# A change to a kernel

A Trainium2 kernel in Tile for eight cores. Each change is traced through the code before it is run; then its result is given, and at the end why.

## The inputs

From the reference program:

~~~python
kernel_name = 'mk_early_fusion_d1_tok_img1024_r4_79979d'
~~~

The reference program's inputs, by name, type and shape, before any split over the cores:

~~~text
x: bfloat16 [16, 3, 96, 96]
txt: bfloat16 [16, 77, 256]
L0_tok_W: bfloat16 [768, 256]
L0_tok_b: bfloat16 [256]
L0_tok_cls_token: bfloat16 [1, 1, 256]
L0_tok_pos_embedding: bfloat16 [1, 37, 256]
L0_tok_gamma: bfloat16 [256]
L0_tok_beta: bfloat16 [256]
L0_attn_W_dq: bfloat16 [128, 256]
L0_attn_W_uq: bfloat16 [256, 128]
L0_attn_W_dkv: bfloat16 [128, 256]
L0_attn_W_uk: bfloat16 [256, 128]
L0_attn_W_uv: bfloat16 [256, 128]
L0_attn_W_o: bfloat16 [256, 256]
L0_ffn_w_gate: bfloat16 [1024, 256]
L0_ffn_w_up: bfloat16 [1024, 256]
L0_ffn_w_down: bfloat16 [256, 1024]
~~~

## The kernel

This version passes the check below.

~~~python
from contextlib import ExitStack
import ml_dtypes
import numpy as np
import concourse.bass as bass
import concourse.tile as tile
from concourse import mybir
from concourse.libnrt import (
    PhysicalAddress,
    get_dma_mask_from_physical,
    logical_to_physical_core_id,
)
F32 = mybir.dt.float32
BF = mybir.dt.bfloat16
HF = mybir.dt.float16
ALU = mybir.AluOpType
ACT = mybir.ActivationFunctionType
AX = mybir.AxisListType
T = 114
E = 256
NH = 16
MAGIC = 1536.0
GROUPS = [list(range(8))]
CORE8 = ("core_a", "core_b", "hbm")
def input_shard_spec():
    return {
        "x": (CORE8, None, None, None),
        "txt": (CORE8, None, None),
        "L0_ffn_w_gate": (CORE8, None),
        "L0_ffn_w_up": (CORE8, None),
        "L0_ffn_w_down": (None, CORE8),
    }
NC_ = 128 + 5 * T
def _positions():
    p0 = np.arange(T)
    p1 = p0.copy()
    p1[:64] = np.arange(64) + 37
    p1[64:101] = np.arange(37)
    return p1, p0
def _consts():
    c = np.zeros((128, NC_), np.float32)
    c[:, :128] = np.eye(128)
    for b, pos in enumerate(_positions()):
        ok = pos[None, :] <= pos[:, None]
        m = np.where(ok, 0.0, -1e30)
        o = 128 + T + 2 * T * b
        c[:T, o : o + T] = m
        c[:T, o + T : o + 2 * T] = m.T
    o = 128
    for i in range(36):
        for r in (1 + i, 65 + i):
            c[i + 1, o + r] = 1
            c[37, o + r] = 1
    for r in (0, 64):
        c[0, o + r] = 1
        c[38, o + r] = 1
    return c.astype(ml_dtypes.bfloat16)
def kernel(tc, ins, outs):
    nc = tc.nc
    out = outs[0]
    W = ins["L0_tok_W"]
    cst_dram = nc.inline_tensor(_consts(), name="cst")
    ET = mybir.EngineType
    with (
        ExitStack() as stack,
        tc.sbuf_pool(name="sb", bufs=1) as sb,
        tc.psum_pool(name="pa", bufs=1) as pa,
    ):
        S = [pa.tile([128, 512], F32, name="S%d" % i) for i in range(4)]
        Q = [pa.tile([128, 512], F32, name="Q%d" % i) for i in range(2)]
        G = [pa.tile([128, 512], F32, name="G%d" % i) for i in range(2)]
        def st_(shape, dt, name):
            return sb.tile(shape, dt, name=name)
        def mm(out, lhsT, rhs, start=True, stop=True):
            nc.tensor.matmul(out, lhsT, rhs, start=start, stop=stop, skip_group_check=True)
        manual = stack.enter_context(ExitStack())
        manual.enter_context(tc.manual_schedule(engines={ET.PE, ET.Activation, ET.DVE, ET.Pool, ET.SP}))
        warm = st_([128, 512], BF, "warm")
        nc.vector.memset(warm[:], 0.0)
        xr = st_([72, 768], BF, "xr")
        nc.sync.dma_start(out=xr[:], in_=ins["x"].rearrange("b c (r p) w -> (b c r) (p w)", p=8))
        cst = st_([128, NC_], BF, "cst")
        nc.scalar.dma_start(out=cst[:, 0 : 128 + T], in_=cst_dram[:, 0 : 128 + T])
        wt = st_([128, 6, E], BF, "wt")
        Wv = W.rearrange("(n q) e -> q n e", q=128)
        nc.sync.dma_start(out=wt[:, 0:3, :], in_=Wv[:, 0:3, :])
        nc.sync.dma_start(out=wt[:, 3:6, :], in_=Wv[:, 3:6, :])
        pbc = st_([39, E], BF, "pbc")
        nc.scalar.dma_start(out=pbc[0:37, :], in_=ins["L0_tok_pos_embedding"][0, :, :])
        nc.gpsimd.dma_start(out=pbc[37:38, :], in_=ins["L0_tok_b"][:].unsqueeze(0))
        nc.gpsimd.dma_start(out=pbc[38:39, :], in_=ins["L0_tok_cls_token"][0, :, :])
        gam = st_([T, E], BF, "gam")
        nc.gpsimd.dma_start(out=gam[:], in_=ins["L0_tok_gamma"][:].partition_broadcast(T))
        tx = st_([T, 2, E], BF, "tx")
        beta = ins["L0_tok_beta"][:]
        txt = ins["txt"]
        fw = st_([128, 3, E], BF, "fw")
        nc.gpsimd.dma_start(out=tx[64:101, 0, :], in_=beta.partition_broadcast(37))
        nc.gpsimd.dma_start(out=fw[:, 0, :], in_=ins["L0_ffn_w_gate"][:, :])
        nc.gpsimd.dma_start(out=tx[0:37, 1, :], in_=beta.partition_broadcast(37))
        nc.gpsimd.dma_start(out=fw[:, 1, :], in_=ins["L0_ffn_w_up"][:, :])
        nc.gpsimd.dma_start(
            out=fw[:, 2, :].rearrange("p (a i) -> p a i", a=2),
            in_=ins["L0_ffn_w_down"].rearrange("(a p) i -> p a i", p=128),
        )
        wuq = st_([128, 2, 128], BF, "wuq")
        nc.sync.dma_start(out=wuq[:], in_=ins["L0_attn_W_uq"].rearrange("(a p) l -> p a l", p=128))
        wdq = st_([128, E], BF, "wdq")
        nc.sync.dma_start(out=wdq[:], in_=ins["L0_attn_W_dq"][:, :])
        nc.scalar.dma_start(out=tx[0:64, 0, :], in_=txt[1, 0:64, :])
        nc.scalar.dma_start(out=tx[37:T, 1, :], in_=txt[0, :, :])
        nc.sync.dma_start(out=tx[101:T, 0, :], in_=txt[1, 64:77, :])
        wuk = st_([128, 2, 128], BF, "wuk")
        nc.sync.dma_start(out=wuk[:], in_=ins["L0_attn_W_uk"].rearrange("(a p) l -> p a l", p=128))
        wdkv = st_([128, E], BF, "wdkv")
        nc.sync.dma_start(out=wdkv[:], in_=ins["L0_attn_W_dkv"][:, :])
        wo = st_([128, 2, E], BF, "wo")
        nc.sync.dma_start(out=wo[:], in_=ins["L0_attn_W_o"].rearrange("(a p) j -> p a j", p=128))
        nc.sync.dma_start(out=cst[:, 128 + T :], in_=cst_dram[:, 128 + T :])
        wuv = st_([128, 2, 128], BF, "wuv")
        nc.gpsimd.dma_start(out=wuv[:], in_=ins["L0_attn_W_uv"].rearrange("(a p) l -> p a l", p=128))
        nc.scalar.preload_act_table_set("natural_log_exp_and_others")
        ident = cst[:, 0:128]
        sel = cst[0:39, 128 : 128 + T]
        o = 128 + T
        maskq = [cst[0:T, o + 2 * T * b : o + 2 * T * b + T] for b in range(2)]
        maskt = [cst[0:T, o + 2 * T * b + T : o + 2 * T * b + 2 * T] for b in range(2)]
        eps = st_([128, 1], F32, "eps")
        nc.vector.memset(eps[:], 1e-5)
        neghalf = st_([128, 1], F32, "neghalf")
        nc.vector.memset(neghalf[:], -0.5)
        onesf = st_([128, 128], F32, "onesf")
        nc.vector.memset(onesf[:], 1.0)
        mq = st_([128, 2, NH, 32], HF, "mq")
        mk = st_([128, 2, NH, 32], HF, "mk")
        xT = st_([128, 12, 37], BF, "xT")
        nc.vector.memset(xT[:, :, 0:1], 0.0)
        nc.vector.memset(mq[:], 0.0)
        nc.vector.memset(mk[:], 0.0)
        negm = [st_([T, NH, 32], BF, "negm%d" % b) for b in range(2)]
        va = [st_([T, NH, 17], HF, "va%d" % b) for b in range(2)]
        for b in range(2):
            nc.vector.memset(negm[b][:], 0.0)
            nc.vector.memset(va[b][:, :, 16:17], 1.0)
        tall = st_([128, 8, 3], F32, "tall")
        wall = [st_([128, 8, E], BF, "wall%d" % t) for t in range(3)]
        oall = st_([T, 8, E], BF, "oall")
        onear = st_([T, 4, E], BF, "onear")
        ofar = st_([T, 8, E], BF, "ofar")
        own = (oall, onear)
        cc = stack.enter_context(
            tc.collective(replica_groups=GROUPS, shared_outs=[t[:] for t in (tall, *wall, oall, onear, ofar)], sems=7)
        )
        fill = Q[0]
        def fillers(n, cols=512):
            for _ in range(n):
                mm(fill[:, 0:cols], warm[:, 0:128], warm[:, 0:cols])
        def fillers2(n, bank):
            for _ in range(n):
                mm(bank[:], warm[:, 0:128], warm[:])
        fillers(5)
        xr2 = st_([72, 6, 8, 16], BF, "xr2")
        nc.vector.tensor_copy(out=xr2[:], in_=xr[:].rearrange("q (p v s) -> q v p s", p=8, v=6))
        for v in range(6):
            mm(
                S[v // 3][:, 72 * (v % 3) : 72 * (v % 3) + 72], xr2[:, v].rearrange("q p s -> q (p s)"),
                ident[0:72, 0:72].rearrange("p (r h) -> p h r", h=2),
            )
        fillers(1)
        for k in range(2):
            nc.vector.tensor_copy(
                out=xT[:, :, 1:].rearrange("p q (r v) -> p q r v", v=6)[:, :, :, 3 * k : 3 * k + 3],
                in_=S[k][:, 0:216].rearrange("p (v q r) -> p q r v", v=3, r=6),
            )
        mm(S[2][0:T, 0:E], sel, pbc[:], True, False)
        for n in range(6):
            c, hf = n // 2, n % 2
            for b in range(2):
                mm(
                    S[2][64 * b : 64 * b + 37, 0:E], xT[:, 6 * hf + 3 * b + c, :],
                    wt[:, n, :], False, n == 5,
                )
        bsel = st_([T, 2], F32, "bsel")
        for b in range(2):
            nc.vector.tensor_reduce(
                out=bsel[:, b : b + 1], in_=ident[0:T, 64 - 64 * b : 101 - 64 * b], axis=AX.X, op=ALU.add
            )
        nc.vector.tensor_scalar(
            out=bsel[:], in0=bsel[:], scalar1=1e4, scalar2=1e4, op0=ALU.mult, op1=ALU.subtract
        )
        kone = st_([128, 1], F32, "kone")
        nc.vector.tensor_reduce(
            out=kone[:], in_=ident.rearrange("p (i r) -> p i r", r=32)[:, :, 16:17], axis=AX.XY, op=ALU.add
        )
        identh = st_([128, 128], HF, "identh")
        nc.vector.tensor_copy(out=identh[:], in_=ident)
        part = st_([128, 3], F32, "part")
        def absum(i):
            nc.vector.tensor_reduce(
                out=part[:, i : i + 1], in_=fw[:, i, :], axis=AX.X, op=ALU.add, apply_absolute_value=True
            )
        absum(0)
        wuqT = st_([128, E], BF, "wuqT")
        pu_ = G[0]
        for a in range(2):
            mm(pu_[:, 128 * a : 128 * a + 128], wuq[:, a, :], ident)
        nc.scalar.copy(out=wuqT[:], in_=pu_[:, 0:E])
        fillers(1)
        pB = G[1]
        mqT = st_([128, 2, E], HF, "mqT")
        for jb in range(2):
            mm(pB[:, 256 * jb : 256 * jb + 256], wuqT[:, 128 * jb : 128 * jb + 128], wdq[:])
        pA = G[0]
        for cb in range(2):
            mm(pA[:, 256 * cb : 256 * cb + 256], wdq[:, 128 * cb : 128 * cb + 128], wuqT[:])
        wT = st_([128, 3, E], BF, "wT")
        pfw = Q[1]
        def fw_t(i):
            for a in range(2):
                mm(
                    pfw[:, 256 * (i % 2) + 128 * a : 256 * (i % 2) + 128 * a + 128],
                    fw[:, i, 128 * a : 128 * a + 128], ident,
                )
        fillers(1)
        fw_t(0)
        fw_t(1)
        fillers(1)
        h = st_([T, 2, E], F32, "h")
        st0 = st_([T, 6], F32, "st0")
        nc.vector.bn_stats(out=st0[:], in_=S[2][0:T, 0:E])
        mv0 = st_([T, 2], F32, "mv0")
        nc.vector.bn_aggr(out=mv0[:], in_=st0[:])
        t0 = st_([T, E], F32, "t0")
        nc.vector.scalar_tensor_tensor(
            out=t0[:], in0=S[2][0:T, 0:E], scalar=mv0[:, 0:1], in1=gam[:], op0=ALU.subtract, op1=ALU.mult
        )
        rb = st_([T, 2], F32, "rb")
        ln0 = st_([T, 1], F32, "ln0")
        nc.scalar.activation(out=ln0[:], in_=mv0[:, 1:2], func=ACT.Ln, bias=eps[0:T, :])
        def rstd0(b):
            nc.scalar.activation(
                out=rb[:, b : b + 1], in_=ln0[:], func=ACT.Exp, scale=-0.5, bias=bsel[:, b : b + 1]
            )
        rstd0(0)
        nc.scalar.copy(out=mqT[:].rearrange("p k e -> p (k e)"), in_=pB[:])
        rstd0(1)
        x1 = [st_([T, E], HF, "x1%d" % b) for b in range(2)]
        m1 = [st_([T, 2], F32, "m1%d" % b) for b in range(2)]
        s1 = [st_([T, 6], F32, "s1%d" % b) for b in range(2)]
        r1, ln1 = [None, None], [None, None]
        x1T = [st_([128, 2, T], HF, "x1T%d" % b) for b in range(2)]
        def blend(b):
            nc.vector.scalar_tensor_tensor(
                out=h[:, b, :], in0=t0[:], scalar=rb[:, b : b + 1], in1=tx[:, b, :], op0=ALU.mult, op1=ALU.add
            )
        def stats(b):
            nc.vector.bn_stats(out=s1[b][:], in_=h[:, b, :])
            nc.vector.bn_aggr(out=m1[b][:], in_=s1[b][:])
        def rstd1(b):
            ln1[b] = st_([T, 1], F32, "ln1%d" % b)
            r1[b] = st_([T, 1], F32, "r1%d" % b)
            nc.scalar.activation(out=ln1[b][:], in_=m1[b][:, 1:2], func=ACT.Ln, bias=eps[0:T, :])
        def rstd1_exp(b):
            nc.scalar.activation(out=r1[b][:], in_=ln1[b][:], func=ACT.Exp, scale=-0.5)
        def normed(b):
            nc.vector.tensor_scalar(
                out=x1[b][:], in0=h[:, b, :], scalar1=m1[b][:, 0:1], scalar2=r1[b][:], op0=ALU.subtract, op1=ALU.mult
            )
        def x1t(b):
            px = (S[0], G[1])[b]
            for a in range(2):
                mm(px[:, a * T : a * T + T], x1[b][:, 128 * a : 128 * a + 128], identh[0:T, 0:T])
            return px
        def x1_evac(b, px):
            eng = (nc.vector.tensor_copy, nc.scalar.copy)[b]
            eng(out=x1T[b][:].rearrange("p a t -> p (a t)"), in_=px[:, 0 : 2 * T])
        woT = st_([128, 2, E], BF, "woT")
        keffT = st_([128, E], HF, "keffT")
        for kc in range(2):
            for a in range(2):
                mm(
                    S[0][:, 256 * kc + 128 * a : 256 * kc + 128 * a + 128],
                    wo[:, a, 128 * kc : 128 * kc + 128], ident,
                )
        for jb in range(2):
            mm(S[3][:, 0:E], wuk[:, jb, :], mqT[:, jb, :], jb == 0, jb == 1)
        nc.scalar.copy(out=woT[:].rearrange("p k e -> p (k e)"), in_=S[0][:])
        blend(0)
        stats(0)
        rstd1(0)
        rstd1_exp(0)
        nc.scalar.copy(out=keffT[:], in_=S[3][:, 0:E])
        nc.scalar.mul(out=mq[:, :, :, 0:16], in_=pA[:].rearrange("p (k h d) -> p k h d", k=2, d=16), mul=0.25)
        absum(1)
        absum(2)
        def mask(i, m):
            mask_bank(S[i], m)
        def mask_bank(bank, m):
            mm(bank[0:T, 0 : 4 * T], ident[0:T, 0:T], m.unsqueeze(1).to_broadcast([T, 4, T]), True, False)
        mask(1, maskq[0])
        veff = st_([128, E], HF, "veff")
        mv = st_([128, 2, E], HF, "mv")
        for jb in range(2):
            mm(Q[0][:, 0:E], wuv[:, jb, :], woT[:, jb, :], jb == 0, jb == 1)
        normed(0)
        px0 = x1t(0)
        nc.scalar.copy(out=veff[:], in_=Q[0][:, 0:E])
        pD = G[1]
        for cb in range(2):
            mm(pD[:, 256 * cb : 256 * cb + 256], wdkv[:, 128 * cb : 128 * cb + 128], keffT[:])
        mm(S[3][:, 0:3], onesf[:], part[:])
        nc.scalar.copy(out=mk[:, :, :, 0:16], in_=pD[:].rearrange("p (k h d) -> p k h d", k=2, d=16))
        tot = st_([128, 3], F32, "tot")
        nc.scalar.copy(out=tot[:], in_=S[3][:, 0:3])
        inc = cc.remote_dma_broadcast_einops(tall[:], tot[:], remote_sem=cc.sems[0], repeat="R p f -> S p R f")
        cc.wait_inc(cc.sems[0], inc, acquire=[tall[:]])
        for cb in range(2):
            mm(S[2][:, 256 * cb : 256 * cb + 256], wdkv[:, 128 * cb : 128 * cb + 128], veff[:])
        blend(1)
        x1_evac(0, px0)
        qT = [st_([128, 4 * T], HF, "qT%d" % b) for b in range(2)]
        q2 = [st_([128, 4 * T], HF, "q2%d" % b) for b in range(2)]
        kT = [st_([128, 4 * T], HF, "kT%d" % b) for b in range(2)]
        pq, pk = Q, G
        def project(b, m, p):
            for c in range(4):
                for kc in range(2):
                    mm(
                        p[:, c * T : c * T + T], m[:, kc, 4 * c : 4 * c + 4, :].rearrange("p h d -> p (h d)"),
                        x1T[b][:, kc, :], c == 0 and kc == 0, kc == 1,
                    )
        def q_evac(b):
            nc.scalar.copy(out=qT[b][:], in_=pq[b][:, 0 : 4 * T])
        def k_evac(b):
            o, i = kT[b][:], pk[b][:, 0 : 4 * T]
            if b == 0:
                nc.vector.tensor_scalar(out=o, in0=i, scalar1=kone[:], scalar2=None, op0=ALU.add)
            else:
                nc.scalar.activation(out=o, in_=i, func=ACT.Identity, bias=kone[:])
        pv = (G[0], Q[0])
        def vv(b):
            for kc in range(2):
                mm(pv[b][0:T, 0:E], x1T[b][:, kc, :], mv[:, kc, :], kc == 0, kc == 1)
        def va_evac(b):
            nc.scalar.copy(
                out=va[b][:, :, 0:16], in_=pv[b][0:T, 0:E].rearrange("p (h d) -> p h d", d=16)
            )
        def scores(banks, lhs, rhs):
            for c in range(4):
                ct = slice(c * T, c * T + T)
                for i, bank in banks:
                    r = slice(32 * i, 32 * i + 32)
                    mm(bank[0:T, ct], lhs[r, ct], rhs[r, ct], False, c == 3)
        def row_max(b, i, bank):
            nc.vector.tensor_reduce(
                out=negm[b][:].rearrange("p (c i) r -> p c i r", i=4)[:, :, i, 16],
                in_=bank[0:T, 0 : 4 * T].rearrange("p (c k) -> p c k", c=4),
                axis=AX.X, op=ALU.max, negate=True,
            )
        def sub_max(b):
            for c in range(4):
                mm(
                    pq[b][:, c * T : c * T + T], negm[b][:, 4 * c : 4 * c + 4, :].rearrange("p h r -> p (h r)"),
                    ident[0:T, 0:T], False, True,
                )
            (nc.scalar.copy, nc.vector.tensor_copy)[b](out=q2[b][:], in_=pq[b][:, 0 : 4 * T])
        ex = [st_([T, 4, 4 * T], BF, "ex%d" % b) for b in range(2)]
        py = (G[0], Q[1])
        def expo(b, i, bank):
            nc.scalar.activation(out=ex[b][:, i, :], in_=bank[0:T, 0 : 4 * T], func=ACT.Exp)
        def pvmm(b, ii):
            for i in ii:
                for c in range(4):
                    hh = 4 * c + i
                    mm(py[b][0:T, 17 * hh : 17 * hh + 17], ex[b][:, i, c * T : c * T + T], va[b][:, hh, :])
        def weight_stats():
            nc.gpsimd.tensor_tensor(out=ws4[:], in0=tall[:, 0:4, :], in1=tall[:, 4:8, :], op=ALU.add)
            nc.gpsimd.tensor_tensor(out=ws2[:], in0=ws4[:, 0:2, :], in1=ws4[:, 2:4, :], op=ALU.add)
            nc.gpsimd.tensor_tensor(out=wmean[:], in0=ws2[:, 0, :], in1=ws2[:, 1, :], op=ALU.add)
            nc.gpsimd.tensor_scalar(
                out=wmean[:], in0=wmean[:], scalar1=1.0 / (1024 * 256), scalar2=1e-5, op0=ALU.mult, op1=ALU.max
            )
            for k in range(2):
                nc.gpsimd.tensor_scalar(
                    out=thr[:, k, :], in0=wmean[:], scalar1=0.5 - k, scalar2=1.0, op0=ALU.mult, op1=ALU.mult
                )
        ws4 = st_([128, 4, 3], F32, "ws4")
        ws2 = st_([128, 2, 3], F32, "ws2")
        wmean = st_([128, 3], F32, "wmean")
        thr = st_([128, 2, 3], F32, "thr")
        sgn = st_([128, 2, 3, E], BF, "sgn")
        tern = [st_([128, E], BF, "tern%d" % t) for t in range(3)]
        def ternary(eng, i):
            for k in range(2):
                eng.tensor_scalar(
                    out=sgn[:, k, i, :], in0=wT[:, i, :], scalar1=thr[:, k, i : i + 1], scalar2=None,
                    op0=(ALU.is_gt, ALU.is_lt)[k],
                )
            eng.tensor_tensor(out=tern[i][:], in0=sgn[:, 0, i, :], in1=sgn[:, 1, i, :], op=ALU.subtract)
        def share(i):
            inc = cc.remote_dma_broadcast_einops(
                wall[i][:], tern[i][:], remote_sem=cc.sems[1 + i], repeat="R p f -> S p R f"
            )
            cc.wait_inc(cc.sems[1 + i], inc, acquire=[wall[i][:]])
        project(0, mq, pq[0])
        project(0, mk, pk[0])
        stats(1)
        rstd1(1)
        nc.vector.tensor_copy(out=wT[:, 0:2, :], in_=pfw[:].rearrange("p (i e) -> p i e", i=2))
        rstd1_exp(1)
        nc.scalar.copy(out=mv[:].rearrange("p k e -> p (k e)"), in_=S[2][:])
        q_evac(0)
        normed(1)
        mask(3, maskq[0])
        mask(0, maskq[0])
        px1 = x1t(1)
        x1_evac(1, px1)
        k_evac(0)
        mask(2, maskq[0])
        weight_stats()
        for a in range(2):
            mm(Q[1][:, 128 * a : 128 * a + 128], fw[:, 2, 128 * a : 128 * a + 128], ident)
        nc.scalar.copy(out=wT[:, 2, :], in_=Q[1][:, 0:E])
        for i in range(3):
            ternary(nc.gpsimd, i)
            share(i)
        scores([(i, S[i]) for i in range(4)], qT[0], kT[0])
        project(1, mk, pk[1])
        k_evac(1)
        project(1, mq, pq[1])
        q_evac(1)
        for i in range(4):
            row_max(0, i, S[i])
        vv(0)
        va_evac(0)
        first = (S[0], S[1], G[1], S[2])
        for bank in first:
            mask_bank(bank, maskq[1])
        scores(list(enumerate(first)), qT[1], kT[1])
        sub_max(0)
        for i in range(4):
            row_max(1, i, first[i])
        second = (S[3], G[0], S[0], S[1])
        for bank in second[:3]:
            mask_bank(bank, maskt[0])
        vv(1)
        va_evac(1)
        mask_bank(second[3], maskt[0])
        scores(list(enumerate(second)), kT[0], q2[0])
        for i in range(4):
            expo(0, i, second[i])
        third = (Q[0], G[1], S[2], S[3])
        mask_bank(Q[0], maskt[1])
        mask_bank(G[1], maskt[1])
        sub_max(1)
        mask_bank(S[2], maskt[1])
        mask_bank(S[3], maskt[1])
        pvmm(0, (0, 1))
        scores(list(enumerate(third)), kT[1], q2[1])
        for i in range(4):
            expo(1, i, third[i])
        pvmm(0, (2, 3))
        fillers2(2, S[1])
        pvmm(1, (0, 1))
        fillers2(1, S[1])
        pvmm(1, (2,))
        fillers2(1, S[1])
        pvmm(1, (3,))
        h1 = [st_([T, E], F32, "h1%d" % b) for b in range(2)]
        xqT = [st_([128, 2, T], BF, "xqT%d" % b) for b in range(2)]
        sg = [st_([T, 3], F32, "sg%d" % b) for b in range(2)]
        sl = [st_([T, 2, 512], F32, "sl%d" % b) for b in range(2)]
        z = [st_([T, 1024], F32, "z%d" % b) for b in range(2)]
        zq = [st_([T, 2, 512], HF, "zq%d" % b) for b in range(2)]
        zT = [st_([128, 8, T], BF, "zT%d" % b) for b in range(2)]
        def small(n, name):
            return st_([T, n], F32, name)
        xqs = [None, None]
        dsq = st_([T, E], BF, "dsq")
        pyv, rs, hs, m2, r2, d, am, qs, qr, sx, ama, rc, qz, sz, sd = ([None, None] for _ in range(15))
        def alloc(b):
            n = "%d" % b
            pyv[b] = py[b][0:T, 0 : 17 * NH].rearrange("p (h d) -> p h d", d=17)
            rs[b] = small(NH, "rs" + n)
            hs[b], m2[b] = small(1, "hs" + n), small(1, "m2" + n)
            for one, w, nm in (
                (r2, 1, "r2"), (am, 1, "am"), (qs, 1, "qs"), (qr, 1, "qr"), (sx, 1, "sx"), (ama, 1, "ama"),
                (rc, 1, "rc"), (qz, 1, "qz"), (sz, 1, "sz"), (sd, 1, "sd"), (d, E, "d"),
            ):
                one[b] = small(w, nm + n)
            xqs[b] = st_([T, E], HF, "xq" + n)
        def head_sum(b):
            nc.vector.reciprocal(out=rs[b][:], in_=pyv[b][:, :, 16])
        def head_norm(b):
            nc.vector.tensor_tensor(
                out=h1[b][:].rearrange("p (h d) -> p h d", d=16), in0=pyv[b][:, :, 0:16],
                in1=rs[b][:].unsqueeze(2).to_broadcast([T, NH, 16]), op=ALU.mult,
            )
        def resid2(b):
            nc.vector.tensor_tensor_reduce(
                out=h1[b][:], in0=h1[b][:], in1=h[:, b, :], scale=1.0, scalar=0.0,
                op0=ALU.add, op1=ALU.add, accum_out=hs[b][:],
            )
        def center2(b):
            nc.vector.tensor_scalar(
                out=d[b][:], in0=h1[b][:], scalar1=256.0, scalar2=hs[b][:], op0=ALU.mult, op1=ALU.subtract
            )
        def var2(b):
            nc.scalar.activation(
                out=dsq[:], in_=d[b][:], func=ACT.Square, scale=1.0 / 4096, accum_out=m2[b][:]
            )
        def rstd2(b):
            nc.gpsimd.tensor_scalar(
                out=r2[b][:], in0=m2[b][:], scalar1=1e-5, scalar2=65536e-10, op0=ALU.add, op1=ALU.mult
            )
            nc.gpsimd.tensor_tensor(out=r2[b][:], in0=r2[b][:], in1=neghalf[0:T], op=ALU.pow)
        def amax2(b):
            nc.vector.tensor_reduce(out=am[b][:], in_=d[b][:], axis=AX.X, op=ALU.max, apply_absolute_value=True)
        def qscale2(b):
            nc.vector.reciprocal(out=qs[b][:], in_=am[b][:])
            nc.vector.tensor_scalar(
                out=qr[b][:], in0=qs[b][:], scalar1=1.0 / (256e-5 * 1e-5 ** 0.5), scalar2=127.0,
                op0=ALU.min, op1=ALU.mult,
            )
        def quant2(b):
            nc.vector.tensor_scalar(
                out=xqs[b][:], in0=d[b][:], scalar1=qr[b][:], scalar2=MAGIC, op0=ALU.mult, op1=ALU.add
            )
        def dequant2(b):
            nc.gpsimd.tensor_scalar(
                out=sx[b][:], in0=am[b][:], scalar1=r2[b][:], scalar2=1.0, op0=ALU.mult, op1=ALU.max
            )
            nc.gpsimd.tensor_scalar(
                out=sg[b][:], in0=wmean[0:T, :], scalar1=sx[b][:], scalar2=1e-5 / 127.0, op0=ALU.mult, op1=ALU.mult
            )
        pxq = [None, None]
        def xq_t(b):
            pxq[b] = G[b]
            for a in range(2):
                mm(pxq[b][:, a * T : a * T + T], xqs[b][:, 128 * a : 128 * a + 128], identh[0:T, 0:T])
        def xq_evac(b):
            nc.scalar.activation(
                out=xqT[b][:].rearrange("p a t -> p (a t)"), in_=pxq[b][:, 0 : 2 * T], func=ACT.Copy, bias=-MAGIC
            )
        def ffn_in(b, hf, t):
            for kc in range(2):
                mm(
                    S[2 * hf + t][0:T, :], xqT[b][:, kc, :],
                    wall[t][:, 4 * hf : 4 * hf + 4, 128 * kc : 128 * kc + 128], kc == 0, kc == 1,
                )
        def silu(b, hf):
            nc.scalar.activation(
                out=sl[b][:, hf, :], in_=S[2 * hf][0:T, :], func=ACT.Silu, scale=sg[b][:, 0:1]
            )
        def zmul(b, hf):
            nc.vector.scalar_tensor_tensor(
                out=z[b][:, 512 * hf : 512 * hf + 512], in0=S[2 * hf + 1][0:T, :], scalar=sg[b][:, 1:2], in1=sl[b][:, hf, :],
                op0=ALU.mult, op1=ALU.mult,
            )
        uu = st_([T, 512], F32, "uu")
        def zmul_pool(b, hf):
            nc.scalar.activation(out=uu[:], in_=S[2 * hf + 1][0:T, :], func=ACT.Copy, scale=sg[b][:, 1:2])
            nc.gpsimd.tensor_tensor(
                out=z[b][:, 512 * hf : 512 * hf + 512], in0=uu[:], in1=sl[b][:, hf, :], op=ALU.mult
            )
        def zmax(b):
            nc.vector.tensor_reduce(
                out=ama[b][:], in_=z[b][:], axis=AX.X, op=ALU.max, apply_absolute_value=True
            )
        def zscale(b):
            nc.vector.reciprocal(out=rc[b][:], in_=ama[b][:])
            nc.vector.tensor_scalar(
                out=qz[b][:], in0=rc[b][:], scalar1=1e5, scalar2=127.0, op0=ALU.min, op1=ALU.mult
            )
            nc.gpsimd.tensor_scalar(
                out=sz[b][:], in0=ama[b][:], scalar1=1e-5, scalar2=1.0 / 127.0, op0=ALU.max, op1=ALU.mult
            )
            nc.gpsimd.tensor_tensor(out=sd[b][:], in0=sz[b][:], in1=wmean[0:T, 2:3], op=ALU.mult)
        parts = [slice(0, 144), slice(144, E)]
        def zquant(b):
            zo = zq[b][:].rearrange("p h f -> p (h f)")
            def on_act(lo, hi):
                nc.scalar.activation(
                    out=zo[:, lo:hi], in_=z[b][:, lo:hi], func=ACT.Copy, scale=qz[b][:], bias=MAGIC
                )
            def on(eng, lo, hi):
                eng.tensor_scalar(
                    out=zo[:, lo:hi], in0=z[b][:, lo:hi], scalar1=qz[b][:], scalar2=MAGIC, op0=ALU.mult, op1=ALU.add
                )
            if b == 0:
                on_act(0, 512)
                on_act(512, 1024)
            else:
                on(nc.vector, 0, 320)
                on(nc.gpsimd, 320, 512)
                on_act(512, 1024)
                for cols in parts:
                    result(0, cols)
        zbanks = (Q[0], Q[1], S[0], S[1])
        zorder = ((0, 1, 2, 3), (0, 2, 3, 1))
        def zq_t(b):
            for i in zorder[b]:
                for j in range(2):
                    a = 2 * i + j
                    mm(
                        zbanks[i][:, j * T : j * T + T], zq[b][:, a // 4, 128 * (a % 4) : 128 * (a % 4) + 128],
                        identh[0:T, 0:T],
                    )
        def z_evac(b, i):
            o = zT[b][:, 2 * i : 2 * i + 2, :].rearrange("p a t -> p (a t)")
            p = zbanks[i][:, 0 : 2 * T]
            if b == 1 and i == 3:
                nc.vector.tensor_scalar(out=o, in0=p, scalar1=-MAGIC, scalar2=None, op0=ALU.add)
            else:
                nc.scalar.activation(out=o, in_=p, func=ACT.Copy, bias=-MAGIC)
        pd = [None, None]
        def down(b, cols=slice(0, E)):
            pd[b] = G[b if cols.start == 0 else 0]
            n = cols.stop - cols.start
            order = [2 * i + j for i in zorder[b] for j in range(2)]
            for a in order:
                mm(pd[b][0:T, 0:n], zT[b][:, a, :], wall[2][:, a, cols], a == order[0], a == order[-1])
        def result(b, cols):
            nc.vector.scalar_tensor_tensor(
                out=own[b][:, 0, cols], in0=pd[b][0:T, cols] if b == 0 else pd[b][0:T, 0 : cols.stop - cols.start], scalar=sd[b][:],
                in1=h1[b][:, cols], op0=ALU.mult, op1=ALU.add,
            )
        alloc(0)
        alloc(1)
        head_sum(0)
        head_norm(0)
        resid2(0)
        center2(0)
        var2(0)
        nc.scalar.preload_act_table(ACT.Silu)
        rstd2(0)
        amax2(0)
        qscale2(0)
        head_sum(1)
        dequant2(0)
        quant2(0)
        fillers2(4, Q[0])
        xq_t(0)
        head_norm(1)
        fillers2(2, Q[0])
        xq_evac(0)
        ffn_in(0, 0, 0)
        resid2(1)
        center2(1)
        var2(1)
        rstd2(1)
        amax2(1)
        qscale2(1)
        dequant2(1)
        quant2(1)
        silu(0, 0)
        ffn_in(0, 1, 0)
        silu(0, 1)
        ffn_in(0, 0, 1)
        xq_t(1)
        xq_evac(1)
        ffn_in(0, 1, 1)
        zmul(0, 0)
        zmul(0, 1)
        zmax(0)
        ffn_in(1, 0, 0)
        silu(1, 0)
        ffn_in(1, 0, 1)
        zmul_pool(1, 0)
        ffn_in(1, 1, 0)
        silu(1, 1)
        ffn_in(1, 1, 1)
        zscale(0)
        zmul(1, 1)
        zquant(0)
        fillers2(3, G[1])
        zq_t(0)
        for i in zorder[0]:
            z_evac(0, i)
        zmax(1)
        down(0)
        zscale(1)
        zquant(1)
        fillers2(1, G[1])
        zq_t(1)
        for i in zorder[1]:
            z_evac(1, i)
        halves = [slice(0, 144), slice(144, E)]
        for cols in halves:
            down(1, cols)
            result(1, cols)
        for arm in tc.SwitchCoreId([ET.Pool, ET.SP, ET.Activation], n=256):
            rank, node = arm.logical % 8, arm.node_id_4
            root = logical_to_physical_core_id(arm.logical - rank, node, trn_type="TRN2")
            to = PhysicalAddress.from_phys(root, node_id=node)
            near = [
                logical_to_physical_core_id(arm.logical - rank + r, node, trn_type="TRN2") for r in range(8)
            ]
            masks = [get_dma_mask_from_physical(p, root) for p in near]
            assert all((m == masks[0]) == (r < 4) for r, m in enumerate(masks))
            from_near = sum(bin(m).count("1") for m in masks[1:4])
            from_far = sum(bin(m).count("1") for m in masks[4:])
            def to_root(b, cols, dst, sem):
                cc.remote_dma(
                    dst[:, rank, cols], own[b][:, 0, cols], remote_sem=cc.sems[sem],
                    pid=to.pnc, routing_id=to.rid, dma_engine_mask=masks[rank],
                )
            def to_all(b, cols, dst, sem):
                cc.remote_dma_broadcast_einops(
                    dst[:, :, cols], own[b][:, 0, cols], remote_sem=cc.sems[sem], repeat="R p f -> S p R f"
                )
            if rank:
                to_root(0, parts[0], oall, 4)
                to_all(0, parts[1], oall, 4)
            if 0 < rank < 4:
                for cols in halves:
                    to_root(1, cols, onear, 5)
            if rank >= 4:
                to_root(1, slice(0, 64), ofar, 6)
                to_all(1, slice(64, 144), ofar, 6)
                to_all(1, halves[1], ofar, 6)
            here = rank == 0
            cc.wait_inc(cc.sems[4], 14 + here * (from_near + from_far), acquire=[oall[:, 1:8]])
            if here:
                cc.wait_inc(cc.sems[5], 2 * from_near, acquire=[onear[:, 1:4]])
            cc.wait_inc(cc.sems[6], 16 + here * from_far, acquire=[ofar[:]])
            if rank == 0:
                first, last = (out.rearrange("(r b) t e -> b t r e", b=2)[i] for i in (1, 0))
                for eng, ranks in ((nc.gpsimd, slice(0, 1)), (nc.sync, slice(1, 8))):
                    eng.dma_start(out=first[37:101, ranks], in_=oall[0:64, ranks])
                    eng.dma_start(out=first[0:37, ranks], in_=oall[64:101, ranks])
                    eng.dma_start(out=first[101:T, ranks], in_=oall[101:T, ranks])
                nc.gpsimd.dma_start(out=last[:, 0], in_=onear[:, 0])
                nc.sync.dma_start(out=last[:, 1:4], in_=onear[:, 1:4])
                nc.scalar.dma_start(out=last[:, 4:8], in_=ofar[:, 4:8])
~~~

## The check

Each version is built for the chip and then run in the instruction-level simulator with its race detector on. The run must end, and the outputs must be finite and agree with the reference within bounds. A version can fail by a data race, a semaphore race, a deadlock, NaN or inf, wrong values, a read of memory that it has not written, or a refusal by the build. The simulator fills memory that was never written with NaN and refuses most reads of bytes that still belong to an earlier tile. Tile gives a tile its slot at its first write; tiles of one tag take their slots in the order in which the code first writes them, while other ready work may be reordered; a deadlock over slots is found when the kernel is built. The race detector takes semaphore waits and drains, with what follows from them, as order. Queue order serves between TensorE's matmuls and transposes, except in the row-tile case below; on another engine it does not order a compute instruction's write after an earlier compute instruction's read, whatever the distance. It also counts as data races, when nothing orders them, two engines on one PSUM bank and 32-partition quadrant, reads included; two matmuls from different row tiles of one tiling mode into one bank and quadrant; and two Pool instructions in which different Q7 cores both read or both write the same 16 partitions, the cores being counted from each operand's start partition. A wait on an engine's compute instruction covers its earlier compute instructions. Most reads of SBUF or PSUM bytes last written under another tensor's name are refused, padding included.

## Change 1, to the kernel above

~~~diff
--- before.py
+++ after.py
@@ -336,12 +336,12 @@
                 nc.vector.tensor_scalar(out=o, in0=i, scalar1=kone[:], scalar2=None, op0=ALU.add)
             else:
                 nc.scalar.activation(out=o, in_=i, func=ACT.Identity, bias=kone[:])
-        pv = (G[0], Q[0])
+        pv = (G[0], S[1])
         def vv(b):
             for kc in range(2):
                 mm(pv[b][0:T, 0:E], x1T[b][:, kc, :], mv[:, kc, :], kc == 0, kc == 1)
         def va_evac(b):
-            nc.scalar.copy(
+            (nc.scalar.copy, nc.vector.tensor_copy)[b](
                 out=va[b][:, :, 0:16], in_=pv[b][0:T, 0:E].rearrange("p (h d) -> p h d", d=16)
             )
         def scores(banks, lhs, rhs):
@@ -439,31 +439,29 @@
         sub_max(0)
         for i in range(4):
             row_max(1, i, first[i])
-        second = (S[3], G[0], S[0], S[1])
-        for bank in second[:3]:
+        va_evac(1)
+        second = (S[3], G[0], S[0], Q[0])
+        for bank in second:
             mask_bank(bank, maskt[0])
+        scores(list(enumerate(second)), kT[0], q2[0])
         vv(1)
-        va_evac(1)
-        mask_bank(second[3], maskt[0])
-        scores(list(enumerate(second)), kT[0], q2[0])
         for i in range(4):
             expo(0, i, second[i])
-        third = (Q[0], G[1], S[2], S[3])
-        mask_bank(Q[0], maskt[1])
+        third = (G[1], S[2], S[3], S[1])
         mask_bank(G[1], maskt[1])
         sub_max(1)
-        mask_bank(S[2], maskt[1])
-        mask_bank(S[3], maskt[1])
+        for bank in third[1:]:
+            mask_bank(bank, maskt[1])
         pvmm(0, (0, 1))
         scores(list(enumerate(third)), kT[1], q2[1])
         for i in range(4):
             expo(1, i, third[i])
         pvmm(0, (2, 3))
-        fillers2(2, S[1])
+        fillers2(2, Q[0])
         pvmm(1, (0, 1))
-        fillers2(1, S[1])
+        fillers2(1, Q[0])
         pvmm(1, (2,))
-        fillers2(1, S[1])
+        fillers2(1, Q[0])
         pvmm(1, (3,))
         h1 = [st_([T, E], F32, "h1%d" % b) for b in range(2)]
         xqT = [st_([128, 2, T], BF, "xqT%d" % b) for b in range(2)]
@@ -634,8 +632,8 @@
         nc.scalar.preload_act_table(ACT.Silu)
         rstd2(0)
         amax2(0)
+        head_sum(1)
         qscale2(0)
-        head_sum(1)
         dequant2(0)
         quant2(0)
         fillers2(4, Q[0])
~~~

### Trace

1. Hunks, in order.
 - `pv = (G[0], S[1])`: batch 1's value projection targets bank S[1] instead of Q[0].
 - `va_evac`: batch 1's copy into `va[1]` moves from ScalarE to VectorE.
 - `va_evac(1)` is now written directly after the `row_max(1, i, first[i])` loop. `vv(1)` is now written after `scores(list(enumerate(second)), kT[0], q2[0])`.
 - `second` becomes (S[3], G[0], S[0], Q[0]), all masked in one loop.
 - `third` becomes (G[1], S[2], S[3], S[1]), with `sub_max(1)` after the first mask.
 - The `fillers2` calls between the `pvmm` calls go to Q[0] instead of S[1].
 - `head_sum(1)` moves ahead of `qscale2(0)`.

 No semaphore, pool tag or tile shape changes.

2. Legality of the VectorE copy. It reads PSUM fp32 `S[1][0:T, 0:E]` as (114, 16, 16) and writes fp16 into SBUF `va[1][:, :, 0:16]`. There is one PSUM input, and the Trainium skill's PSUM page allows VectorE to read PSUM. The 4-byte rule concerns writes into PSUM, and this output is in SBUF. The operand is legal.

3. Who writes S[1] before `va_evac(1)` reads it? In written order the accesses to S[1] are:
 - `mask(1, maskq[0])`, then `scores` of batch 0, then `row_max(0, 1, S[1])`;
 - `mask_bank(S[1], maskq[1])`, because `first = (S[0], S[1], G[1], S[2])`;
 - `scores(list(enumerate(first)), qT[1], kT[1])`, where i = 1 is S[1];
 - `row_max(1, 1, first[1])`;
 - then `va_evac(1)`.

 `vv(1)` comes later, after `mask_bank` over `second` and the `scores` over `second`. At the copy the bank therefore holds batch 1's masked scores for the heads 4c+1, and not `x1T[1]` times `mv`.

4. Could scheduling put `vv(1)` ahead of the copy? The whole section sits under `tc.manual_schedule` for PE, Activation, DVE, Pool and SP. Dependencies come from the written order of accesses. The copy is a read followed by a matmul write to the same bytes, so the later `vv(1)` must wait for the copy. Tile keeps the meaning of the written order, and that order hands `va[1]` the scores. No second `va_evac(1)` exists, and nothing rewrites `va[1]` before `pvmm(1, ...)`. The suspicion stands: `va[1]` has the wrong contents.

5. What numbers land in `va[1]`? `_positions()` returns `p1, p0`, so batch 1 uses `p0 = arange(114)`. `maskq[1]` at row q, column k is 0 for k <= q and -1e30 otherwise, repeated for four c blocks of 114 columns. The copy takes columns 0 to 255: all of c = 0, all of c = 1, and the first 28 columns of c = 2.
 - Row 0: column 0 is a finite score. Columns 1 to 113 are about -1e30, column 114 is finite, and columns 115 to 227 are about -1e30.
 - Row 57: columns 0 to 57 are finite, and 58 to 113 are about -1e30.
 - Row 113: every column is finite.

 `va` is declared `HF`, fp16, whose largest finite magnitude is 65504. Rounding -1e30 to fp16 gives -inf. Thus `va[1][0, 0, 1:16]` is -inf, and all 16 values of `va[1][0, 1, 0:16]` are -inf too.

6. Do these infinities reach an output? `pvmm(1, ...)` computes `py[1][0:T, 17*hh : 17*hh+17]` from `ex[1][:, i, c*T : c*T+T]` and `va[1][:, hh, :]`, contracting over the key k on 114 partitions.
 - For hh = 0, column d = 1, key k = 0 carries -inf.
 - Key 0 is visible to every query, so its weight is normally positive and the term is -inf.
 - Were a weight 0, as it is for masked pairs of later keys, 0 times -inf is NaN.

 Either way the sum is not finite. The denominator, column 16, is still the memset 1.0, so `head_sum(1)` is finite. `head_norm(1)` then puts -inf or NaN into `h1[1]`. `resid2(1)` sums that into `hs[1]`, and `center2(1)` subtracts one infinity from another, giving NaN. Finally `result(1, cols)` adds `in1=h1[b][:, cols]` into `onear`, so non-finite numbers reach `last`. No later step clamps `h1[1]`.

7. Does a race or refused read come earlier? S[1] columns 0 to 455 on rows 0 to 113 are written by the mask before the copy, so that read meets written data. The copy shares VectorE with `row_max(1, 1, ...)`, both reads. `vv(1)` is a TensorE write that Tile orders after the copy. `mask_bank(S[1], maskt[1])` then follows `vv(1)` on TensorE with `start=True`, clearing the bits. By that point the values `vv(1)` computed are discarded unread, which agrees with step 4.

8. Q[0] as the fourth bank of `second`. `sub_max(0)` accumulates onto Q[0] and ScalarE copies it to `q2[0]`. The mask write then waits for that copy through the tracked read, and `scores` needs `q2[0]` anyway. `expo(0, 3, Q[0])` reads it, and the later fillers into Q[0] wait for that read. Those fillers are followed by `zq_t`, whose matmuls start afresh. This closes.

9. The remaining banks.
 - `third` reuses G[1] and S[2], last read by `row_max(1, 2)` and `row_max(1, 3)`, and S[3], last read by `expo(0, 0)`.
 - `pvmm(0)` writes G[0] after `expo(0, 1)`, by tracked dependency. `pvmm(1)` writes Q[1] after the `q2[1]` copy.
 - Q[1]'s accumulation by `sub_max(1)` still sits on `project(1, mq, pq[1])`, with no write to Q[1] between.

 Each order is a same-bank dependency that Tile tracks.

10. Queue order and deadlock. On VectorE, `va_evac(1)` waits only for matmuls already issued, since its S[1] contents come from the earlier scores. `head_sum(1)` before `qscale2(0)` waits for `pvmm(1, ...)`, which TensorE issues before `xq_t(0)`. Those matmuls need nothing from `qscale2(0)`. No cycle forms.

11. Weighing. One fault is certain on every schedule: `va_evac(1)` reads S[1] before `vv(1)` writes it, so fp16 `va[1]` receives masked scores. The -1e30 entries become -inf there, then NaN downstream. Plain wrong values would be the result only if the cast clamped to 65504. No race, stall or refusal precedes it. The forecast is a non-finite value, first in `va[1]` and then in batch 1's output.

Verdict before the run: it produces NaN or inf (chance of passing: 2 in 100).

### Result

The version produced NaN or inf.

~~~text
concourse.bass_interp.WorkerFailure: Worker process crashed during simulation: 1 (exit code 1), 2 (exit code 1), 3 (exit code 1), 4 (exit code 1), 5 (exit code 1), 6 (exit code 1), 7 (exit code 1), 8 (exit code 1)
Worker 1 raised bass_rust.NonfiniteError: va1_164 has 120 nonfinite elements, 6.191950464396285%
(The other workers' errors are in this exception's `raised`, and on stderr.)
~~~

## Trying a fix

Steps 3 to 5 found it. The message's 6.19% makes 120 of 1938 elements, or 114 x 17: one head of `va1`. Head 0 masks 15 + 14 + ... + 1 = 120 entries. `va_evac(1)` must follow `vv(1)`; moving the copy keeps the change's TensorE order.

~~~diff
--- before.py
+++ after.py
@@ -440,5 +440,4 @@
         for i in range(4):
             row_max(1, i, first[i])
-        va_evac(1)
         second = (S[3], G[0], S[0], Q[0])
         for bank in second:
@@ -446,4 +445,5 @@
         scores(list(enumerate(second)), kT[0], q2[0])
         vv(1)
+        va_evac(1)
         for i in range(4):
             expo(0, i, second[i])
~~~

The VectorE copy now reads the projection, and `mask_bank(S[1], maskt[1])` waits for that read. VectorE stalls at the copy until `vv(1)`, which TensorE reaches after needing only ScalarE's `q2[0]`; no cycle forms, since the `q2[1]` copy comes later on both sides. Bank, tile and semaphore counts stay as they were. The remaining risk is a second fault in the bank rotation that the non-finite value hid; the recount of its readers finds none. Chance of passing: 93 in 100.

The patched version passed the check.

The run confirms that `va_evac(1)` after `vv(1)` removes the non-finite values; it was not run on a chip. This cures the fault and keeps the bank rotation, the VectorE copy and TensorE's order, giving up only the copy's early place. "needing only ScalarE's `q2[0]`" is false: `va_evac(0)` must also free `G[0]`, and VectorE's `row_max` reads must free `S[3]`, `S[0]` and `S[1]`. No run tested the `head_sum(1)` move alone.

## Why change 1 failed

The deciding rule is Tile's: it tracks dependencies in the order in which the code writes the accesses, so the earlier copy cannot see the later `vv(1)`. The starting kernel wrote `vv(1)` directly before `va_evac(1)`, and that order protected the copy. On a chip the copy would likewise take scores in place of the projection, so batch 1 would be wrong whatever the fp16 cast does with -1e30 (not run).

The trace in hindsight. The forecast was right and by the true cause. Steps 3 and 4 decided it by listing who wrote `S[1]` before the copy and refusing to let the later `vv(1)` overtake. Step 5 supplied the overflow.

One false step: step 3 says "In written order the accesses to S[1] are" and begins with `mask(1, maskq[0])`. The image transposes into `S[v // 3]` (v = 3 to 5) and the `tensor_copy` of `S[k]` come before it. The verdict is unaffected.

The result settles step 11's doubt about a clamping cast: the simulator's copy gave nonfinite values. The failure came in `va[1]` itself, before the output propagation of step 6 was needed. The patched version's pass agrees with steps 8 to 10, which found no fault in the bank rotation or the queue order.

To carry over. When a change moves a PSUM evacuation or retargets its bank, check that the matmul producing its data is written before it; otherwise the copy takes whatever the bank's previous user left, here masked scores that overflow fp16.
